# A change to a kernel

A Trainium2 kernel in Tile. Each change is traced through the code before it is run; then its result is given, and at the end why.

## The inputs

The reference program's inputs, by name, type and shape:

~~~text
L0_attn_x: float32 [8, 1024, 256]
L0_attn_Wq: float32 [256, 256]
L0_attn_bq: float32 [256]
L0_attn_Wk: float32 [256, 256]
L0_attn_bk: float32 [256]
L0_attn_Wv: float32 [256, 256]
L0_attn_bv: float32 [256]
L0_attn_Wo: float32 [256, 256]
L0_attn_bo: float32 [256]
L0_ffn_w_freq_real: float32 [256, 256]
L0_ffn_w_freq_imag: float32 [256, 256]
L0_ffn_bias: float32 [256]
L1_attn_W_kqv: float32 [256, 768]
L1_attn_m: float32 [16, 1, 1]
L1_ffn_ln1_weight: float32 [256]
L1_ffn_ln1_bias: float32 [256]
L1_ffn_ln2_weight: float32 [256]
L1_ffn_ln2_bias: float32 [256]
L1_ffn_qkv_weight: float32 [512, 256]
L1_ffn_proj_weight: float32 [256, 256]
L1_ffn_router_weight: float32 [256, 8]
L1_ffn_moe_w1: float32 [8, 256, 1024]
L1_ffn_moe_w2: float32 [8, 1024, 256]
~~~

## The kernel

This version passes the check below. Parts that the changes do not touch are left out, as marked.

~~~python
# ... lines 1 to 3 stand in the diff
from concourse import mybir
from concourse.masks import make_identity
from concourse._compat import with_exitstack
F32 = mybir.dt.float32
BF16 = mybir.dt.bfloat16
I32 = mybir.dt.int32
AF = mybir.ActivationFunctionType
ALU = mybir.AluOpType
AX = mybir.AxisListType
PSUM = bass.MemoryType.PSUM
DRAM = bass.MemoryType.DRAM
P = 128
EPS = 1e-5
# ... lines 17 to 49 left out
):
    nc = tc.nc
    N, S, D = x.shape
    H = m1.shape[1] * 4
    HD = D // H
    E, _, F = w1.shape
    NB = S // P
    NT = N * NB
    CAP = -(-(N * S * 2 * 5) // (E * 4))
    GS = 512 if CAP % 512 == 0 else P
    SH = min(S, 512)
    TG = min(NB, 4)
    NHG = H // 4
    ctx.enter_context(nc.allow_non_contiguous_dma(reason="small parameter layouts"))
    const = ctx.enter_context(tc.tile_pool(name="const", bufs=1))
    dram = ctx.enter_context(tc.tile_pool(name="dram", bufs=1, space=DRAM))
    small = ctx.enter_context(tc.tile_pool(name="small", bufs=4))
    def big(name):
        return bigs[-1].tile([P, 1024], F32, tag="big", name=name)
    quarters, bigs = [], []
    def quarter(name):
        return quarters[-1].tile([P, 512], F32, tag="s", name=name)
    xmid = dram.tile([N * S, D], F32, tag="xmid", name="xmid")
# ... lines 73 to 76 left out
    def load_col(ap, name, pool=const):
        t = pool.tile([P, 2], F32, tag=name, name=name)
        nc.gpsimd.dma_start(out=t, in_=ap.rearrange("(c p) -> p c", p=P))
        return t
    def load_row(ap, name, width, pool=const):
        t = pool.tile([P, width], F32, tag=name, name=name)
        nc.gpsimd.dma_start(out=t, in_=ap.partition_broadcast(P))
# ... lines 84 to 90 stand in the diff
    wq_s = load_w(wq0, "wq_s", D, early)
    wo_s = load_w(wo0, "wo_s", D, early)
    wqk_s = early.tile([P, 2, 2, 512], F32, tag="wqk_s", name="wqk_s")
    nc.scalar.dma_start(out=wqk_s, in_=wqk1.rearrange("(c p) t f -> p c t f", p=P))
    wv1_s = load_w(wv1, "wv1_s", D, early)
    bq_c = load_col(bq0, "bq_c", early)
    bk_c = load_col(bk0, "bk_c", early)
    bv_c = load_col(bv0, "bv_c", early)
    bo_r = load_row(bo0, "bo_r", D, early)
    fb_r = load_row(fbias, "fb_r", D, early)
    m_c = early.tile([P, NHG], F32, tag="m_c", name="m_c")
    nc.gpsimd.dma_start(out=m_c, in_=m1)
    kpos = early.tile([P, S], F32, tag="kpos", name="kpos")
    nc.sync.dma_start(out=kpos, in_=pos[0])
    qpos = early.tile([P, S], F32, tag="qpos", name="qpos")
    nc.sync.dma_start(out=qpos, in_=pos[1])
# ... lines 107 to 111 left out
    ident = const.tile([P, P], F32, tag="ident", name="ident")
    make_identity(nc, ident)
    mhalf = const.tile([P, max(N, NB)], F32, tag="mhalf", name="mhalf")
    nc.gpsimd.memset(mhalf, -0.5)
    ident_h = early.tile([P, P], BF16, tag="ident_h", name="ident_h")
    nc.vector.tensor_copy(out=ident_h, in_=ident)
    masks = []
    for name, way in (("late_keys", 1), ("early_queries", -1)):
# ... lines 120 to 132 left out
        masks.append(t)
# ... lines 134 to 138 left out
    for e in range(E):
        nc.sync.dma_start(
            out=xg[e * CAP : (e + 1) * CAP, :].rearrange("(p r) d -> p r d", p=P),
            in_=zero.unsqueeze(1).to_broadcast([P, CAP // P, D]),
        )
    state = {"flip": 0}
    def evacuate(dst, src):
        state["flip"] ^= 1
        if state["flip"]:
            nc.vector.tensor_copy(out=dst, in_=src)
        else:
            nc.scalar.copy(out=dst, in_=src)
    def evacuate_affine(dst, src, w, b):
        state["flip"] ^= 1
        if state["flip"]:
            nc.vector.tensor_scalar(
                out=dst, in0=src, scalar1=w, scalar2=b, op0=ALU.mult, op1=ALU.add
            )
        else:
            nc.scalar.activation(dst, src, AF.Identity, bias=b, scale=w)
    def transpose_blocks(dst, src, nblk, name, affine=None):
        for c in range(2):
            for j0 in range(0, nblk, 4):
                jn = min(4, nblk - j0)
                pt = quarter(f"{name}_{c}_{j0}")
                for j in range(jn):
                    nc.tensor.transpose(
                        pt[:, j * P : (j + 1) * P],
                        src[:, j0 + j, c * P : (c + 1) * P],
                        ident,
                    )
                d = dst[:, c, j0 * P : (j0 + jn) * P]
                if affine is None:
                    evacuate(d, pt[:, : jn * P])
                else:
                    w, b = affine
                    evacuate_affine(d, pt[:, : jn * P], w[:, c : c + 1], b[:, c : c + 1])
    def layernorm(outs, ins, name):
        g = len(ins)
        st = small.tile([P, g, 6], F32, tag="ln_st", name=f"{name}_st", padded_shape=[P, 8, 6])
        mv = small.tile([P, g, 2], F32, tag="ln_mv", name=f"{name}_mv", padded_shape=[P, 8, 2])
        rs = small.tile([P, g], F32, tag="ln_rs", name=f"{name}_rs", padded_shape=[P, 8])
        for i in range(g):
            nc.vector.bn_stats(out=st[:, i, :], in_=ins[i])
            nc.vector.bn_aggr(out=mv[:, i, :], in_=st[:, i, :])
        nc.gpsimd.tensor_scalar(
            out=rs, in0=mv[:, :, 1], scalar1=EPS, scalar2=None, op0=ALU.add
        )
        nc.gpsimd.tensor_tensor(out=rs, in0=rs, in1=mhalf[:, :g], op=ALU.pow)
        for i in range(g):
            nc.vector.tensor_scalar(
                out=outs[i],
                in0=ins[i],
                scalar1=mv[:, i, 0:1],
                scalar2=rs[:, i : i + 1],
                op0=ALU.subtract,
                op1=ALU.mult,
            )
    def token_matmul(ps, lhs_t, j0, jn, rhs, width=D):
        for j in range(jn):
            for c in range(2):
                nc.tensor.matmul(
                    ps[:, j * width : (j + 1) * width],
                    lhsT=lhs_t[:, c, (j0 + j) * P : (j0 + j + 1) * P],
                    rhs=rhs[:, c, :],
                    start=(c == 0),
                    stop=(c == 1),
                )
    def feature_matmul(ps, rhs_t, w, o0):
        for s0 in range(0, S, SH):
            for c in range(2):
                nc.tensor.matmul(
                    ps[:, s0 : s0 + SH],
                    lhsT=w[:, c, o0 : o0 + P],
                    rhs=rhs_t[:, c, s0 : s0 + SH],
                    start=(c == 0),
                    stop=(c == 1),
                )
    weff = early.tile([P, 2, D], F32, tag="weff", name="weff")
    with tc.tile_pool(name="dftp", bufs=1) as dp:
# ... lines 219 to 224 left out
        for t, terms in enumerate((((0, 0), (1, 1)), ((1, 0), (0, 2)))):
            for kc in range(2):
                pt = quarter(f"dft_{t}_{kc}")
# ... lines 228 to 239 left out
        for dc in range(2):
# ... lines 241 to 248 left out
                        start=(n_mm == 0),
                        stop=(n_mm == 3),
                    )
                    n_mm += 1
            nc.vector.tensor_copy(out=weff[:, dc, :], in_=pt[:, :D])
    VE = 32
    with (
# ... lines 256 to 263 stand in the diff
        tc.tile_pool(name="outs", bufs=2) as outp,
# ... lines 265 to 272 stand in the diff
            t = valp.tile([P, NB, H, VE], F32, tag=f"vv{u}", name=f"vv{u}")
            nc.gpsimd.memset(t, 0.0)
            nc.gpsimd.memset(t[:, :, :, HD : HD + 1], 1.0)
            vvs.append(t)
            t = valp.tile([P, NB, P], F32, tag=f"nm{u}", name=f"nm{u}")
            nc.gpsimd.memset(t, 0.0)
            nms.append(t)
# ... lines 280 to 443 stand in the diff
                (0, ((3, 0), (2, 0), (1, 0), (0, 0))),
                (512, ((7, 0), (7, 1), (6, 0), (5, 0), (4, 0), (6, 1), (5, 1), (4, 1))),
            )
# ... lines 447 to 453 stand in the diff
            diag = k0 + kn == (i + 1) * P
            for u in range(2):
                r0 = 32 * (2 * pair + u)
                nc.tensor.matmul(
                    ps[:, u, :kn],
                    lhsT=qt[r0 : r0 + 32, i * P : (i + 1) * P],
                    rhs=kt[r0 : r0 + 32, k0 : k0 + kn],
# ... lines 461 to 463 left out
            def rest():
# ... lines 465 to 467 left out
                    )
                nc.vector.tensor_reduce(
                    out=mxs[g % 2][:, i, 2 * pair : 2 * pair + 2, half],
                    in_=ps[:, :, :kn],
                    axis=AX.X,
                    op=ALU.max,
# ... lines 474 to 492 stand in the diff
                in1=qt[:, i0 * P : (i0 + 4) * P],
# ... lines 494 to 500 stand in the diff
            diag = kb * P >= q0
            for u in range(2):
                r0 = 32 * (2 * pair + u)
                nc.tensor.matmul(
                    st[:, u, :w],
                    lhsT=kt[r0 : r0 + 32, kb * P : (kb + 1) * P],
                    rhs=qt1[r0 : r0 + 32, q0 + off : q0 + 512],
# ... lines 508 to 510 left out
            pT = ptp.tile([P, 2, 512], F32, tag="pT", name=f"pT{n}_{g}_{q0}_{kb}_{pair}")
            def rest():
# ... lines 513 to 516 left out
                nc.scalar.activation(pT[:, :, :w], st[:, :, :w], AF.Exp)
            return pT, rest
        pvs = {}
        def products(n, g, q0, kb, tiles):
            if kb == 0:
                pvs[n, g, q0] = ps_pv.tile([P, 512], F32, tag="pv", name=f"pv{n}_{g}_{q0}")
            pv, vv = pvs[n, g, q0], vvs[n % 2]
            off = max(0, kb * P - q0)
            for hh in range(4):
                nc.tensor.matmul(
                    pv[32 * hh : 32 * hh + 32, off:512],
                    lhsT=vv[:, kb, 4 * g + hh, :],
                    rhs=tiles[hh // 2][:, hh % 2, : 512 - off],
                    start=(kb == 0),
# ... lines 531 to 537 stand in the diff
            po = quarter(f"po{n}_{g}_{q0}")
            for k in range(4):
# ... lines 540 to 545 stand in the diff
            ah = outp.tile([P, 4, 4, HD], F32, tag="ah", name=f"ah{n}_{g}_{q0}")
            nc.vector.tensor_tensor(
                out=ah,
                in0=po4[:, :, :, :HD],
# ... lines 550 to 555 stand in the diff
                out=xh_, in0=xh_, in1=ah.rearrange("p i h d -> p i (h d)"), op=ALU.add
# ... lines 557 to 572 stand in the diff
                    rests = []
                    if cur:
                        tiles[pair], r = weights(*cur, q0, kb, 1 - pair)
                        rests.append(r)
                    if nxt:
# ... lines 578 to 617 stand in the diff
    wqkv_s = load_w(wqkv, "wqkv_s", 512)
    wproj_s = load_w(wproj, "wproj_s", D)
    xpool = ctx.enter_context(tc.tile_pool(name="xres", bufs=1))
    xh = []
    for j in range(NB):
        t = xpool.tile([P, N, D], F32, tag=f"x{j}", name=f"xh{j}")
        nc.sync.dma_start(
            out=t, in_=xmid.rearrange("(n j p) d -> j p n d", j=NB, p=P)[j]
        )
        xh.append(t)
    logits = const.tile([P, N, NB, E], F32, tag="logits", name="logits")
    route = ctx.enter_context(tc.tile_pool(name="route", bufs=1))
# ... lines 630 to 632 left out
    with ExitStack() as disp:
        xmp = disp.enter_context(tc.tile_pool(name="xm", bufs=1))
        xm = [
            xmp.tile([P, N, D], F32, tag=f"xm{j}", name=f"xm{j}") for j in range(NB)
        ]
        with (
            tc.tile_pool(name="lT", bufs=2) as ltp,
            tc.tile_pool(name="qd", bufs=2) as qdp,
            tc.tile_pool(name="prod", bufs=2) as prp,
            tc.tile_pool(name="sc", bufs=1) as scp,
        ):
            QH = 4
            for j in range(NB):
                here = [xh[j][:, n, :] for n in range(N)]
                mine = [xm[j][:, n, :] for n in range(N)]
                layernorm(mine, here, f"ln1_{j}")
# ... lines 649 to 651 left out
                kv = qdp.tile([P, N, D], F32, tag="kv", name=f"kv{j}")
                for s0 in range(0, N, 2):
                    ps = big(f"qkv{j}_{s0}")
                    for s in range(2):
                        for c in range(2):
                            nc.tensor.matmul(
                                ps[:, s * 512 : (s + 1) * 512],
                                lhsT=lT[:, c, (s0 + s) * P : (s0 + s + 1) * P],
# ... lines 660 to 664 left out
                    nc.scalar.copy(out=qq[:, s0 : s0 + 2, :], in_=ps3[:, :, :D])
                    nc.scalar.copy(out=kv[:, s0 : s0 + 2, :], in_=ps3[:, :, D:])
                def by_kv(a):
                    return a.rearrange("p s (g r d) -> p s g r d", r=2, d=HD)
                kv4 = kv.rearrange("p s (t g d) -> p s t g d", t=2, d=HD)
                keys, values = kv4[:, :, 0], kv4[:, :, 1]
                sc = scp.tile([P, N, N, H], F32, tag="sc", name=f"sc{j}")
                nc.gpsimd.memset(sc, NEG * HD**0.5)
                for b in range(N):
                    for s0 in range(b, N, QH):
                        sn = min(QH, N - s0)
                        pr = prp.tile([P, QH, D], F32, tag="pr", name=f"pr{j}_{b}_{s0}")
                        for r in range(2):
                            nc.vector.tensor_tensor(
                                out=by_kv(pr[:, :sn, :])[:, :, :, r, :],
                                in0=by_kv(qq[:, s0 : s0 + sn, :])[:, :, :, r, :],
                                in1=keys[:, s0 - b : s0 - b + sn],
                                op=ALU.mult,
                            )
                        nc.vector.tensor_reduce(
                            out=sc[:, b, s0 : s0 + sn, :],
                            in_=pr[:, :sn, :].rearrange("p s (h d) -> p s h d", d=HD),
                            axis=AX.X,
                            op=ALU.add,
# ... lines 689 to 694 left out
                nc.vector.tensor_tensor(
                    out=scf,
                    in0=scf,
                    in1=mx.unsqueeze(1).to_broadcast([P, N, N * H]),
                    op=ALU.subtract,
                )
                nc.scalar.activation(scf, scf, AF.Exp, scale=1.0 / HD**0.5)
                nc.vector.tensor_reduce(
                    out=mx, in_=sc.rearrange("p b s h -> p (s h) b"), axis=AX.X, op=ALU.add
                )
                nc.vector.reciprocal(out=mx, in_=mx)
                nc.vector.tensor_tensor(
                    out=scf,
                    in0=scf,
                    in1=mx.unsqueeze(1).to_broadcast([P, N, N * H]),
                    op=ALU.mult,
                )
                acc = qdp.tile([P, N, D], F32, tag="qa", name=f"acc{j}")
                for b in range(N):
                    for s0 in range(b, N, QH):
                        sn = min(QH, N - s0)
                        if b == 0:
                            pr = acc[:, s0 : s0 + sn, :]
                        else:
                            pr = prp.tile([P, QH, D], F32, tag="pr", name=f"pa{j}_{b}_{s0}")
                            pr = pr[:, :sn, :]
                        for r in range(2):
                            nc.gpsimd.tensor_tensor(
                                out=by_kv(pr)[:, :, :, r, :],
                                in0=values[:, s0 - b : s0 - b + sn],
# ... lines 725 to 771 left out
        with tc.tile_pool(name="rt", bufs=1) as rt:
# ... lines 773 to 786 left out
            before = rt.tile([P, P], F32, tag="before", name="before")
# ... lines 788 to 912 left out
    with (
        tc.tile_pool(name="we", bufs=2) as we,
        tc.tile_pool(name="xe", bufs=3) as xe,
        tc.tile_pool(name="he", bufs=2) as he,
# ... lines 917 to 958 left out
    with tc.tile_pool(name="yg", bufs=8) as yg:
        outv = out.rearrange("n (j p) d -> j p n d", p=P)
        for j in range(NB):
            blocks = [xh[j][:, n, :] for n in range(N)]
# ... lines 963 to 985 left out
def _laid_out(inputs):
    import numpy as np
    g = {k: np.ascontiguousarray(v) for k, v in inputs.items()}
    D = g["L0_attn_Wq"].shape[0]
    H = g["L1_attn_m"].shape[0]
    HD = D // H
# ... lines 992 to 994 left out
    S = g["L0_attn_x"].shape[1]
    at = np.arange(S)
# ... lines 997 to 1052 left out
~~~

## The check

Each version is built for the chip and then run in the instruction-level simulator with its race detector on. The run must end, and the outputs must be finite and agree with the reference within bounds. A version can fail by a data race, a semaphore race, a deadlock, NaN or inf, wrong values, a read of memory that it has not written, or a refusal by the build. The simulator fills memory that was never written with NaN and refuses most reads of bytes that still belong to an earlier tile. Tile gives a tile its slot at its first write; tiles of one tag take their slots in the order in which the code first writes them, while other ready work may be reordered; a deadlock over slots is found when the kernel is built. The race detector takes semaphore waits and drains, with what follows from them, as order. Queue order serves between TensorE's matmuls and transposes, except in the row-tile case below; on another engine it does not order a compute instruction's write after an earlier compute instruction's read, whatever the distance. It also counts as data races, when nothing orders them, two engines on one PSUM bank and 32-partition quadrant, reads included; two matmuls from different row tiles of one tiling mode into one bank and quadrant; and two Pool instructions in which different Q7 cores both read or both write the same 16 partitions, the cores being counted from each operand's start partition. A wait on an engine's compute instruction covers its earlier compute instructions. Most reads of SBUF or PSUM bytes last written under another tensor's name are refused, padding included.

## Change 1, to the kernel above

~~~diff
--- before.py
+++ after.py
@@ -1,3 +1,4 @@
+from collections import deque
 from contextlib import ExitStack
 import concourse.bass as bass
 import concourse.tile as tile
@@ -84,7 +85,6 @@
         return t
     first = ExitStack()
     quarters.append(first.enter_context(tc.tile_pool(name="ps_s1", bufs=1, space=PSUM)))
-    bigs.append(first.enter_context(tc.tile_pool(name="ps_b1", bufs=1, space=PSUM)))
     early = first.enter_context(tc.tile_pool(name="early", bufs=1))
     wk_s = load_w(wk0, "wk_s", D, early)
     wv_s = load_w(wv0, "wv_s", D, early)
@@ -256,8 +256,9 @@
         tc.tile_pool(name="xr", bufs=2) as xrp,
         tc.tile_pool(name="xT", bufs=2) as xtp,
         tc.tile_pool(name="rows", bufs=4) as rows,
+        tc.tile_pool(name="halves", bufs=3) as halves,
         tc.tile_pool(name="keys", bufs=6) as keyp,
-        tc.tile_pool(name="query", bufs=5) as queryp,
+        tc.tile_pool(name="query", bufs=4) as queryp,
         tc.tile_pool(name="query1", bufs=2) as query1p,
         tc.tile_pool(name="vals", bufs=1) as valp,
         tc.tile_pool(name="pT", bufs=4) as ptp,
@@ -265,8 +266,11 @@
         tc.tile_pool(name="stat", bufs=2) as stat,
         tc.tile_pool(name="ps_st", bufs=1, space=PSUM) as ps_st,
         tc.tile_pool(name="ps_mx", bufs=1, space=PSUM) as ps_mx,
+        tc.tile_pool(name="ps_bank", bufs=2, space=PSUM) as ps_bank,
         tc.tile_pool(name="ps_pv", bufs=1, space=PSUM) as ps_pv,
-        tc.manual_schedule(engines={nc.tensor.engine}),
+        tc.manual_schedule(
+            engines={nc.tensor.engine, nc.scalar.engine, nc.vector.engine, nc.gpsimd.engine}
+        ),
     ):
         vvs, nms, mxs = [], [], []
         for u in range(2):
@@ -280,164 +284,325 @@
             t = valp.tile([P, NB, 4, 2], F32, tag=f"mx{u}", name=f"mx{u}")
             nc.gpsimd.memset(t, -3.0e38)
             mxs.append(t)
-        def row(name):
-            return rows.tile([P, 1024], F32, tag="row", name=name)[:, :S]
-        def elu(ps, bias, name):
-            z = row(f"{name}_z")
-            nc.scalar.activation(z, ps[:, :S], AF.Identity, bias=bias)
-            e = row(f"{name}_e")
-            nc.vector.tensor_scalar(out=e, in0=z, scalar1=0.0, scalar2=None, op0=ALU.min)
-            nc.scalar.activation(e, e, AF.Exp)
-            nc.vector.scalar_tensor_tensor(
-                out=z, in0=e, scalar=-1.0, in1=z, op0=ALU.add, op1=ALU.max
-            )
-            return z
+        queue = {e: deque() for e in ("SP", "PE", "ACT", "DVE", "POOL")}
+        now = [0]
+        class Task:
+            def __init__(self, engine, cost, fn, needs=()):
+                self.engine, self.cost, self.fn, self.needs = engine, cost, fn, list(needs)
+                self.step = None
+                queue[engine].append(self)
+            def ready(self):
+                return all(
+                    t.step is not None and (t.engine == self.engine or t.step < now[0])
+                    for t in self.needs
+                )
+        class Done:
+            engine, step = None, None
+        def issue(budget):
+            now[0] += 1
+            for e, q in queue.items():
+                spent = 0.0
+                while q and spent < budget[e] and q[0].ready():
+                    t = q.popleft()
+                    t.fn()
+                    t.step = now[0]
+                    spent += t.cost
+        class Ring:
+            def __init__(self, pool, tag, shape, bufs):
+                self.pool, self.tag, self.shape, self.bufs = pool, tag, shape, bufs
+                self.uses = []
+            def take(self, name):
+                use = Use(self, name)
+                self.uses.append(use)
+                if len(self.uses) > self.bufs:
+                    use.free = self.uses.pop(0).readers
+                return use
+        class Use:
+            def __init__(self, ring, name):
+                self.ring, self.name, self.tile = ring, name, None
+                self.free, self.readers = [], []
+            def get(self):
+                if self.tile is None:
+                    r = self.ring
+                    self.tile = r.pool.tile(r.shape, F32, tag=r.tag, name=self.name)
+                return self.tile
+        norms = Ring(stat, "norms", [P, 4, 9], 4)
+        sumr = Ring(stat, "sums", [P, 4], 4)
+        xr = Ring(xrp, "x", [P, NB, D], 2)
+        bank = Ring(ps_bank, "bank", [P, 512], 2)
+        row = Ring(rows, "row", [P, 1024], 4)
+        half_row = Ring(halves, "half", [P, 512], 3)
+        tall = Ring(xtp, "xT", [P, 2, S], 2)
+        keyr = Ring(keyp, "keys", [P, 1024], 6)
+        queryr = Ring(queryp, "query", [P, 1024], 4)
         xs, keys, queries, queries1 = {}, {}, {}, {}
+        def norm_tasks(xn, name, needs):
+            out = []
+            for j0 in range(0, NB, 4):
+                use = norms.take(f"{name}_{j0}")
+                stats = []
+                for i in range(4):
+                    def stat_(i=i, j0=j0, use=use):
+                        t = use.get()
+                        nc.vector.bn_stats(out=t[:, i, 0:6], in_=xn.get()[:, j0 + i, :])
+                        nc.vector.bn_aggr(out=t[:, i, 6:8], in_=t[:, i, 0:6])
+                    stats.append(Task("DVE", 0.57, stat_, needs[j0 + i] + use.free))
+                def root(use=use):
+                    t = use.get()
+                    rs = t[:, :, 8]
+                    nc.gpsimd.tensor_scalar(
+                        out=rs, in0=t[:, :, 7], scalar1=EPS, scalar2=None, op0=ALU.add
+                    )
+                    nc.gpsimd.tensor_tensor(out=rs, in0=rs, in1=mhalf[:, :4], op=ALU.pow)
+                r = Task("POOL", 2.0, root, stats)
+                for i in range(4):
+                    def apply(i=i, j0=j0, use=use):
+                        b = xn.get()[:, j0 + i, :]
+                        nc.gpsimd.tensor_scalar(
+                            out=b,
+                            in0=b,
+                            scalar1=use.get()[:, i, 6:7],
+                            scalar2=use.get()[:, i, 8:9],
+                            op0=ALU.subtract,
+                            op1=ALU.mult,
+                        )
+                    out.append([Task("POOL", 0.4, apply, [r])])
+                    use.readers += out[-1]
+            return out
+        def transpose_tasks(xn, name, needs):
+            use = tall.take(name)
+            made = []
+            for j0 in range(0, NB, 4):
+                made.append([])
+                for c in range(2):
+                    ps = bank.take(f"{name}_{c}_{j0}")
+                    def turn(ps=ps, c=c, j0=j0):
+                        for j in range(4):
+                            nc.tensor.transpose(
+                                ps.get()[:, j * P : (j + 1) * P],
+                                xn.get()[:, j0 + j, c * P : (c + 1) * P],
+                                ident,
+                            )
+                    t = Task("PE", 0.66, turn, ps.free + sum(needs[j0 : j0 + 4], []))
+                    def out(ps=ps, c=c, j0=j0):
+                        nc.scalar.copy(
+                            out=use.get()[:, c, j0 * P : (j0 + 4) * P], in_=ps.get()
+                        )
+                    t = Task("ACT", 0.58, out, [t, *use.free])
+                    ps.readers.append(t)
+                    made[-1].append(t)
+            return use, made
+        def feature_tasks(ps, s0, use, weight, needs):
+            for c in range(2):
+                def mm(c=c):
+                    nc.tensor.matmul(
+                        ps.get(),
+                        lhsT=weight(c),
+                        rhs=use.get()[:, c, s0 : s0 + 512],
+                        start=(c == 0),
+                        stop=(c == 1),
+                    )
+                t = Task("PE", 0.87, mm, ps.free + needs)
+                use.readers.append(t)
+            return t
+        def token_tasks(ps, j0, use, weight, needs):
+            for j in range(2):
+                def mm(j=j):
+                    for c in range(2):
+                        nc.tensor.matmul(
+                            ps.get()[:, j * D : (j + 1) * D],
+                            lhsT=use.get()[:, c, (j0 + j) * P : (j0 + j + 1) * P],
+                            rhs=weight[:, c, :],
+                            start=(c == 0),
+                            stop=(c == 1),
+                        )
+                t = Task("PE", 0.87, mm, ps.free + needs)
+                use.readers.append(t)
+            return t
+        def elu_tasks(name, use, made, w, bias, hc):
+            z, e = row.take(f"{name}_z"), row.take(f"{name}_e")
+            parts = []
+            for s0 in range(0, S, 512):
+                ps = bank.take(f"{name}_{s0}")
+                t = feature_tasks(
+                    ps, s0, use, lambda c: w[:, c, hc * P : (hc + 1) * P], made[s0 // 512]
+                )
+                def out(ps=ps, s0=s0):
+                    nc.scalar.activation(
+                        z.get()[:, s0 : s0 + 512], ps.get(), AF.Identity, bias=bias
+                    )
+                t = Task("ACT", 0.6, out, [t, *z.free])
+                ps.readers.append(t)
+                parts.append(t)
+            def low():
+                nc.vector.tensor_scalar(
+                    out=e.get(), in0=z.get(), scalar1=0.0, scalar2=None, op0=ALU.min
+                )
+            t = Task("DVE", 0.7, low, parts + e.free)
+            t = Task("ACT", 1.05, lambda: nc.scalar.activation(e.get(), e.get(), AF.Exp), [t])
+            def join():
+                nc.vector.scalar_tensor_tensor(
+                    out=z.get(), in0=e.get(), scalar=-1.0, in1=z.get(), op0=ALU.add, op1=ALU.max
+                )
+            return z, e, Task("DVE", 1.23, join, [t])
         def pre(n):
-            xn = xrp.tile([P, NB, D], F32, tag="x", name=f"x{n}")
-            nc.sync.dma_start(out=xn, in_=x[n].rearrange("(j p) d -> p j d", p=P))
-            xs[n] = xn
-            blocks = [xn[:, j, :] for j in range(NB)]
-            xT = xtp.tile([P, 2, S], F32, tag="xT", name=f"xTa{n}")
-            transpose_blocks(xT, xn, NB, f"ta{n}")
-            yield
-            vT = xtp.tile([P, 2, S], F32, tag="xT", name=f"vT{n}")
+            xs[n] = xn = xr.take(f"x{n}")
+            def load():
+                nc.sync.dma_start(out=xn.get(), in_=x[n].rearrange("(j p) d -> p j d", p=P))
+            made = [[Task("SP", 1.0, load, xn.free)]] * NB
+            xT, made = transpose_tasks(xn, f"xTa{n}", made)
+            vT = tall.take(f"vT{n}")
+            v_made = []
             for hc in range(2):
-                sums = stat.tile([P, 2], F32, tag="sums", name=f"sums{n}_{hc}")
-                ps = big(f"k{n}_{hc}")
-                feature_matmul(ps, xT, wk_s, hc * P)
-                kf = elu(ps, bk_c[:, hc : hc + 1], f"k{n}_{hc}")
-                kk = row(f"kk{n}_{hc}")
-                nc.vector.tensor_scalar(
-                    out=kk,
-                    in0=kf,
-                    scalar1=1.0,
-                    scalar2=None,
-                    op0=ALU.add,
-                    op1=ALU.add,
-                    accum_out=sums[:, 0:1],
-                )
-                yield
-                ps = big(f"v{n}_{hc}")
-                feature_matmul(ps, xT, wv_s, hc * P)
-                nc.vector.scalar_tensor_tensor(
-                    out=kf,
-                    in0=ps[:, :S],
-                    scalar=bv_c[:, hc : hc + 1],
-                    in1=kk,
-                    op0=ALU.add,
-                    op1=ALU.mult,
-                    accum_out=sums[:, 1:2],
-                )
-                yield
-                ps = big(f"q{n}_{hc}")
-                feature_matmul(ps, xT, wq_s, hc * P)
-                qf = elu(ps, bq_c[:, hc : hc + 1], f"q{n}_{hc}")
-                nc.vector.tensor_scalar(out=qf, in0=qf, scalar1=1.0, scalar2=None, op0=ALU.add)
-                z = row(f"zz{n}_{hc}")
-                nc.vector.tensor_scalar(
-                    out=z,
-                    in0=qf,
-                    scalar1=sums[:, 0:1],
-                    scalar2=1e-6,
-                    op0=ALU.mult,
-                    op1=ALU.add,
-                )
-                nc.vector.reciprocal(out=z, in_=z)
-                nc.vector.scalar_tensor_tensor(
-                    out=vT[:, hc, :],
-                    in0=qf,
-                    scalar=sums[:, 1:2],
-                    in1=z,
-                    op0=ALU.mult,
-                    op1=ALU.mult,
-                )
-                yield
-            for j0 in range(0, NB, TG):
-                ps = big(f"o{n}_{j0}")
-                token_matmul(ps, vT, j0, TG, wo_s)
-                g = rows.tile([P, 1024], F32, tag="row", name=f"g{n}_{j0}")
-                g3 = g[:, : TG * D].rearrange("p (j d) -> p j d", d=D)
-                nc.vector.tensor_tensor(
-                    out=g3,
-                    in0=ps[:, : TG * D].rearrange("p (j d) -> p j d", d=D),
-                    in1=bo_r.unsqueeze(1).to_broadcast([P, TG, D]),
-                    op=ALU.add,
-                )
-                nc.scalar.activation(g[:, : TG * D], g[:, : TG * D], AF.Gelu_apprx_tanh)
-                nc.gpsimd.tensor_tensor(
-                    out=xn[:, j0 : j0 + TG, :], in0=xn[:, j0 : j0 + TG, :], in1=g3, op=ALU.add
-                )
-                yield
-            layernorm(blocks, blocks, f"lna{n}")
-            yield
-            xT = xtp.tile([P, 2, S], F32, tag="xT", name=f"xTb{n}")
-            transpose_blocks(xT, xn, NB, f"tb{n}")
-            yield
-            for j0 in range(0, NB, TG):
-                ps = big(f"f{n}_{j0}")
-                token_matmul(ps, xT, j0, TG, weff)
-                g = rows.tile([P, 1024], F32, tag="row", name=f"fg{n}_{j0}")
-                g3 = g[:, : TG * D].rearrange("p (j d) -> p j d", d=D)
-                nc.vector.tensor_tensor(
-                    out=g3,
-                    in0=ps[:, : TG * D].rearrange("p (j d) -> p j d", d=D),
-                    in1=fb_r.unsqueeze(1).to_broadcast([P, TG, D]),
-                    op=ALU.add,
-                )
-                nc.gpsimd.tensor_tensor(
-                    out=xn[:, j0 : j0 + TG, :], in0=xn[:, j0 : j0 + TG, :], in1=g3, op=ALU.add
-                )
-                yield
-            layernorm(blocks, blocks, f"lnb{n}")
-            yield
-            xT = xtp.tile([P, 2, S], F32, tag="xT", name=f"xTc{n}")
-            transpose_blocks(xT, xn, NB, f"tc{n}")
-            yield
-            vv = vvs[n % 2]
-            for j0 in range(0, NB, TG):
-                ps = big(f"vv{n}_{j0}")
-                token_matmul(ps, xT, j0, TG, wv1_s)
-                nc.scalar.copy(
-                    out=vv[:, j0 : j0 + TG, :, :HD],
-                    in_=ps[:, : TG * D].rearrange("p (j h d) -> p j h d", j=TG, d=HD),
-                )
-                yield
+                sums = sumr.take(f"sums{n}_{hc}")
+                z, e, t = elu_tasks(f"k{n}_{hc}", xT, made, wk_s, bk_c[:, hc : hc + 1], hc)
+                def plus(z=z, e=e, sums=sums):
+                    nc.scalar.activation(
+                        e.get(), z.get(), AF.Identity, bias=1.0, accum_out=sums.get()[:, 0:1]
+                    )
+                kk = Task("ACT", 1.25, plus, [t, *sums.free])
+                kv = []
+                for s0 in range(0, S, 512):
+                    ps = bank.take(f"v{n}_{hc}_{s0}")
+                    t = feature_tasks(
+                        ps, s0, xT, lambda c, hc=hc: wv_s[:, c, hc * P : (hc + 1) * P], made[s0 // 512]
+                    )
+                    def times(ps=ps, s0=s0, z=z, e=e, sums=sums, hc=hc):
+                        nc.vector.scalar_tensor_tensor(
+                            out=z.get()[:, s0 : s0 + 512],
+                            in0=ps.get(),
+                            scalar=bv_c[:, hc : hc + 1],
+                            in1=e.get()[:, s0 : s0 + 512],
+                            op0=ALU.add,
+                            op1=ALU.mult,
+                            accum_out=sums.get()[:, 1 + s0 // 512 : 2 + s0 // 512],
+                        )
+                    t = Task("DVE", 0.8, times, [t, kk])
+                    ps.readers.append(t)
+                    kv.append(t)
+                z.readers += kv
+                e.readers += kv
+                def total(sums=sums):
+                    u = sums.get()
+                    nc.gpsimd.tensor_tensor(
+                        out=u[:, 3:4], in0=u[:, 1:2], in1=u[:, 2:3], op=ALU.add
+                    )
+                kv = Task("POOL", 0.2, total, kv)
+                z, e, t = elu_tasks(f"q{n}_{hc}", xT, made, wq_s, bq_c[:, hc : hc + 1], hc)
+                def plus(z=z):
+                    nc.gpsimd.tensor_scalar(
+                        out=z.get(), in0=z.get(), scalar1=1.0, scalar2=None, op0=ALU.add
+                    )
+                def scaled(z=z, e=e, sums=sums):
+                    nc.gpsimd.tensor_scalar(
+                        out=e.get(),
+                        in0=z.get(),
+                        scalar1=sums.get()[:, 0:1],
+                        scalar2=1e-6,
+                        op0=ALU.mult,
+                        op1=ALU.add,
+                    )
+                t = Task("POOL", 1.12, plus, [t])
+                zz = Task("POOL", 1.12, scaled, [t, kk])
+                for s0 in range(0, S, 256):
+                    def over(s0=s0, e=e):
+                        r = e.get()[:, s0 : s0 + 256]
+                        nc.vector.reciprocal(out=r, in_=r)
+                    r = Task("DVE", 1.65, over, [zz])
+                for s0 in range(0, S, 512):
+                    def value(s0=s0, z=z, e=e, sums=sums, hc=hc):
+                        nc.vector.scalar_tensor_tensor(
+                            out=vT.get()[:, hc, s0 : s0 + 512],
+                            in0=z.get()[:, s0 : s0 + 512],
+                            scalar=sums.get()[:, 3:4],
+                            in1=e.get()[:, s0 : s0 + 512],
+                            op0=ALU.mult,
+                            op1=ALU.mult,
+                        )
+                    t = Task("DVE", 0.69, value, [r, kv, *vT.free])
+                    v_made.append(t)
+                    for u in (z, e, sums):
+                        u.readers.append(t)
+            def added(name, use, weight, bias, needs, gelu):
+                out = []
+                for j0 in range(0, NB, 2):
+                    ps = bank.take(f"{name}{n}_{j0}")
+                    g = half_row.take(f"{name}g{n}_{j0}")
+                    t = token_tasks(ps, j0, use, weight, needs)
+                    def shifted(ps=ps, g=g):
+                        nc.vector.tensor_tensor(
+                            out=g.get().rearrange("p (j d) -> p j d", d=D),
+                            in0=ps.get().rearrange("p (j d) -> p j d", d=D),
+                            in1=bias.unsqueeze(1).to_broadcast([P, 2, D]),
+                            op=ALU.add,
+                        )
+                    t = Task("DVE", 0.69, shifted, [t, *g.free])
+                    ps.readers.append(t)
+                    if gelu:
+                        def act(g=g):
+                            nc.scalar.activation(g.get(), g.get(), AF.Gelu_apprx_tanh)
+                        t = Task("ACT", 0.58, act, [t])
+                    def plus(g=g, j0=j0):
+                        nc.gpsimd.tensor_tensor(
+                            out=xn.get()[:, j0 : j0 + 2, :],
+                            in0=xn.get()[:, j0 : j0 + 2, :],
+                            in1=g.get().rearrange("p (j d) -> p j d", d=D),
+                            op=ALU.add,
+                        )
+                    t = Task("POOL", 1.2, plus, [t])
+                    g.readers.append(t)
+                    out += [[t], [t]]
+                return out
+            made = added("o", vT, wo_s, bo_r, v_made, True)
+            made = norm_tasks(xn, f"lna{n}", made)
+            xT, made = transpose_tasks(xn, f"xTb{n}", made)
+            made = added("f", xT, weff, fb_r, made[0] + made[1], False)
+            made = norm_tasks(xn, f"lnb{n}", made)
+            xT, made = transpose_tasks(xn, f"xTc{n}", made)
+            for j0 in range(0, NB, 2):
+                ps = bank.take(f"vv{n}_{j0}")
+                t = token_tasks(ps, j0, xT, wv1_s, made[j0 // 4])
+                def out(ps=ps, j0=j0):
+                    nc.scalar.copy(
+                        out=vvs[n % 2][:, j0 : j0 + 2, :, :HD],
+                        in_=ps.get().rearrange("p (j h d) -> p j h d", j=2, d=HD),
+                    )
+                t = Task("ACT", 0.6, out, [t])
+                ps.readers.append(t)
             for g in range(NHG):
+                keys[n, g], queries[n, g] = keyr.take(f"kt{n}_{g}"), queryr.take(f"qt{n}_{g}")
                 for t in (1, 0):
-                    ps = big(f"qk{n}_{t}_{g}")
-                    for s0 in range(0, S, SH):
-                        for c in range(2):
-                            nc.tensor.matmul(
-                                ps[:, s0 : s0 + SH],
-                                lhsT=wqk_s[:, c, t, g * P : (g + 1) * P],
-                                rhs=xT[:, c, s0 : s0 + SH],
-                                start=(c == 0),
-                                stop=(c == 1),
-                            )
-                    if t == 0:
-                        qt = queryp.tile([P, 1024], F32, tag="query", name=f"qt{n}_{g}")
-                        nc.vector.scalar_tensor_tensor(
-                            out=qt[:, :S],
-                            in0=qpos,
-                            scalar=m_c[:, g : g + 1],
-                            in1=ps[:, :S],
-                            op0=ALU.mult,
-                            op1=ALU.add,
-                        )
-                        queries[n, g] = qt
-                    else:
-                        kt = keyp.tile([P, 1024], F32, tag="keys", name=f"kt{n}_{g}")
-                        nc.vector.scalar_tensor_tensor(
-                            out=kt[:, :S],
-                            in0=ps[:, :S],
-                            scalar=1.0 / D**0.5,
-                            in1=kpos,
-                            op0=ALU.mult,
-                            op1=ALU.add,
-                        )
-                        keys[n, g] = kt
-                    yield
+                    dst = keys[n, g] if t else queries[n, g]
+                    for s0 in range(0, S, 512):
+                        ps = bank.take(f"qk{n}_{t}_{g}_{s0}")
+                        mm = feature_tasks(
+                            ps,
+                            s0,
+                            xT,
+                            lambda c, t=t, g=g: wqk_s[:, c, t, g * P : (g + 1) * P],
+                            made[s0 // 512],
+                        )
+                        def out(ps=ps, s0=s0, t=t, g=g, dst=dst):
+                            if t:
+                                nc.vector.scalar_tensor_tensor(
+                                    out=dst.get()[:, s0 : s0 + 512],
+                                    in0=ps.get(),
+                                    scalar=1.0 / D**0.5,
+                                    in1=kpos[:, s0 : s0 + 512],
+                                    op0=ALU.mult,
+                                    op1=ALU.add,
+                                )
+                            else:
+                                nc.vector.scalar_tensor_tensor(
+                                    out=dst.get()[:, s0 : s0 + 512],
+                                    in0=qpos[:, s0 : s0 + 512],
+                                    scalar=m_c[:, g : g + 1],
+                                    in1=ps.get(),
+                                    op0=ALU.mult,
+                                    op1=ALU.add,
+                                )
+                        ev = Task("DVE", 0.69, out, [mm, *dst.free])
+                        ps.readers.append(ev)
         PIECES = [
             ((q0, kb), mx)
             for q0, order in (
@@ -447,7 +612,7 @@
             for kb, mx in enumerate(order)
         ]
         def maxima(n, g, i, half, pair):
-            kt, qt = keys[n, g], queries[n, g]
+            kt, qt = keys[n, g].get(), queries[n, g].get()
             k0 = 512 * half
             kn = min(512, (i + 1) * P - k0)
             ps = ps_mx.tile([P, 2, 512], F32, tag="mx", name=f"s{n}_{g}_{i}_{half}_{pair}")
@@ -474,19 +639,22 @@
                 )
             return rest
         def shift(n, g, i0):
-            nm, qt = nms[g % 2], queries[n, g]
+            nm, qt = nms[g % 2], queries[n, g].get()
             if i0 == 0:
                 queries1[n, g] = query1p.tile([P, 1024], F32, tag="query1", name=f"qu{n}_{g}")
             qt1 = queries1[n, g]
+            yield
             nc.vector.tensor_reduce(
                 out=nm[:, i0 : i0 + 4, :].rearrange("p i (h e) -> p i h e", e=32)[:, :, :, HD],
                 in_=mxs[g % 2][:, i0 : i0 + 4],
                 axis=AX.X,
                 op=ALU.max,
             )
+            yield
             pt = quarter(f"nt{n}_{g}_{i0}")
             for k in range(4):
                 nc.tensor.transpose(pt[:, k * P : (k + 1) * P], nm[:, i0 + k, :], ident)
+            yield
             nc.vector.tensor_tensor(
                 out=qt1[:, i0 * P : (i0 + 4) * P],
                 in0=pt,
@@ -494,7 +662,7 @@
                 op=ALU.add,
             )
         def weights(n, g, q0, kb, pair):
-            kt, qt1 = keys[n, g], queries1[n, g]
+            kt, qt1 = keys[n, g].get(), queries1[n, g]
             off = max(0, kb * P - q0)
             w = 512 - off
             st = ps_st.tile([P, 2, 512], F32, tag="st", name=f"st{n}_{g}_{q0}_{kb}_{pair}")
@@ -531,7 +699,7 @@
                     stop=(kb == q0 // P + 3),
                 )
         def close(n, g, q0):
-            xn, pv = xs[n], pvs.pop((n, g, q0))
+            xn, pv = xs[n].get(), pvs.pop((n, g, q0))
             o = outp.tile([P, 512], F32, tag="o", name=f"ov{n}_{g}_{q0}")
             nc.scalar.copy(out=o, in_=pv)
             yield
@@ -540,6 +708,7 @@
                 nc.tensor.transpose(
                     po[:, k * P : (k + 1) * P], o[:, k * P : (k + 1) * P], ident
                 )
+            yield
             po4 = po.rearrange("p (i h e) -> p i h e", h=4, e=VE)
             rs = stat.tile([P, 4, 4], F32, tag="rsum", name=f"rs{n}_{g}_{q0}")
             nc.vector.reciprocal(out=rs, in_=po4[:, :, :, HD])
@@ -550,6 +719,7 @@
                 in1=rs.unsqueeze(3).to_broadcast([P, 4, 4, HD]),
                 op=ALU.mult,
             )
+            yield
             i0 = q0 // P
             xh_ = xn[:, i0 : i0 + 4, g * 4 * HD : (g + 1) * 4 * HD]
             nc.gpsimd.tensor_tensor(
@@ -557,16 +727,21 @@
             )
         def after(n):
             xn = xs.pop(n)
-            blocks = [xn[:, j, :] for j in range(NB)]
-            layernorm(blocks, blocks, f"lnc{n}")
-            nc.sync.dma_start(
-                out=xmid[n * S : (n + 1) * S, :].rearrange("(j p) d -> p j d", p=P), in_=xn
-            )
-        def drain(steps):
-            for _ in steps:
-                pass
-        def run(cur, nxt, ahead, share):
-            waiting, closing, done = [], iter(()), 0.0
+            made = norm_tasks(xn, f"lnc{n}", [[]] * NB)
+            def store():
+                nc.sync.dma_start(
+                    out=xmid[n * S : (n + 1) * S, :].rearrange("(j p) d -> p j d", p=P),
+                    in_=xn.get(),
+                )
+            xn.readers.append(Task("SP", 1.0, store, sum(made, [])))
+        SHARE = {"SP": 9.0, "PE": 0.8, "ACT": 0.7, "DVE": 0.9, "POOL": 1.5}
+        AMPLE = {"SP": 9.0, "PE": 9.0, "ACT": 9.0, "DVE": 9.0, "POOL": 9.0}
+        staged, waiting = [], []
+        def advance():
+            for s_ in list(staged):
+                if next(s_, 0) == 0:
+                    staged.remove(s_)
+        def run(cur, nxt, last):
             tiles = {}
             for k, ((q0, kb), (i, half)) in enumerate(PIECES):
                 for pair in range(2):
@@ -578,40 +753,44 @@
                         rests.append(maxima(*nxt, i, half, pair))
                     for r in rests:
                         r()
-                    if pair == 0:
-                        next(closing, None)
-                        if waiting:
-                            products(*waiting.pop(0))
-                            if k == 4:
-                                closing = close(*cur, 0)
-                                next(closing)
-                    else:
+                    advance()
+                    if pair == 0 and waiting:
+                        w = waiting.pop(0)
+                        products(*w)
+                        if w[3] == w[2] // P + 3:
+                            staged.append(close(*w[:3]))
+                            next(staged[-1])
+                    elif pair == 1:
                         if cur:
                             waiting.append((*cur, q0, kb, (tiles[1], tiles[0])))
-                        if nxt and k == 5:
-                            shift(*nxt, 0)
-                    done += share / 24
-                    while done >= 1:
-                        next(ahead, None)
-                        done -= 1
-            if nxt:
-                shift(*nxt, 4)
-            if cur:
-                products(*waiting.pop(0))
-                for _ in close(*cur, 512):
-                    pass
-        for _ in pre(0):
-            pass
-        run(None, (0, 0), iter(()), 0)
+                        if nxt and k in (3, 11):
+                            staged.append(shift(*nxt, 0 if k == 3 else 4))
+                            next(staged[-1])
+                    if cur and cur[1] == 0 and k == 3 and pair == 0:
+                        if cur[0] > 0:
+                            after(cur[0] - 1)
+                        if cur[0] + 1 < N:
+                            pre(cur[0] + 1)
+                    behind = len(queue["PE"]) > last - (2 * k + pair)
+                    issue({**SHARE, "PE": 1.7} if behind else SHARE)
+        def drain():
+            while any(queue.values()):
+                issue(AMPLE)
+        pre(0)
+        drain()
+        run(None, (0, 0), 0)
         for n in range(N):
-            ahead = pre(n + 1) if n + 1 < N else iter(())
             for g in range(NHG):
                 if g == NHG - 1:
-                    for _ in ahead:
-                        pass
+                    drain()
                 nxt = (n, g + 1) if g + 1 < NHG else (n + 1, 0)
-                run((n, g), nxt if nxt[0] < N else None, ahead, 10 if g < NHG - 1 else 0)
-            after(n)
+                run((n, g), nxt if nxt[0] < N else None, 24 * (NHG - 1 - g))
+        products(*waiting.pop(0))
+        staged.append(close(N - 1, NHG - 1, 512))
+        while staged:
+            advance()
+        after(N - 1)
+        drain()
     first.close()
     quarters.append(ctx.enter_context(tc.tile_pool(name="ps_s2", bufs=2, space=PSUM)))
     bigs.append(ctx.enter_context(tc.tile_pool(name="ps_b2", bufs=2, space=PSUM)))
~~~

### Trace

1. Hunks, in order.
- Import of `deque`.
- `ps_b1` (one `big` slot, 2 banks) is removed, so `bigs` is empty until `ps_b2`.
- New SBUF pool `halves` (3 × [P,512]); `query` goes from 5 to 4 bufs.
- New PSUM pool `ps_bank` (2 × [P,512]); `manual_schedule` now covers PE, ACT, DVE and POOL.
- `pre` becomes Tasks on per-engine queues with Rings (`norms` 4, `sums` 4, `x` 2, `bank` 2, `row` 4, `half` 3, `xT` 2, `keys` 6, `query` 4); arithmetic moves to ACT and POOL.
- `maxima` and `weights` use `.get()`.
- `shift` and `close` gain yields; both use `quarter` (`ps_s1`, bufs 1).
- `after` becomes Tasks; `run` is rewritten, and `shift(nxt,0)` moves from k==5 to k==3.

2. Sizes. `PIECES` has kb 0..3 for q0=0 and 0..7 for q0=512, so S=1024 and NB=8. D=256 follows from two chunks of 128. The rings for `keys` and `query` and `VE=32` fit HD=16, H=16, NHG=4.

3. PSUM: `ps_s1` 1 + `ps_st` 2 + `ps_mx` 2 + `ps_bank` 2 + `ps_pv` 1 = 8 banks, the same as before with `ps_b1`. SBUF gains 6 KiB (`halves`), loses 4 KiB (`query`), and `norms` is small. The total cannot be formed. `big` is no longer called in the first phase of the printed code; lines 219-248 are partly left out.

4. Do ring depths match pool depths? `norms` and `sumr` are Rings of 4 on `stat`, which has `bufs=2`. So `use.free` guards only the use four back, while the slot comes from the use two back. With fixed order on every engine, does a first write precede a reader of the tile two back?
- `sums`: use (n,hc) is first written by ACT `plus` (`kk`). Two back is (n-1,hc), whose last readers are `value` tasks of `pre(n-1)`, all emitted by a `drain()` before `pre(n)` is queued. Closed.
- `norms`: each `norm_tasks` takes two uses (j0=0,4), exactly the 2 slots. `lnb` stats need `added("f")`, which follows `xTb`, which needs the `lna` applies. Closed for that pair.
- `lnc(n-1)` is queued by `after` just before `pre(n+1)`. Its applies sit in the POOL queue ahead of `total`; the `lna(n+1)` stats need POOL `plus` tasks later in that FIFO. The applies are therefore emitted first. `lnb(n)` was drained before `lnc(n-1)`'s successor is queued. No slot cycle arises.

5. `keys` and `query` Uses never get readers, so `dst.free` is empty and emission is gated only by position.
- `keys` has 6 slots: kt(n+1,0) and kt(n+1,1) fit beside four of n. kt(n+1,2) takes the slot of kt(n,0), last read in run (n,0). kt(n+1,3) takes that of kt(n,1), last read by `weights` in run (n,1).
- `query` has 4 slots: qt(n+1,g) reuses qt(n,g). It is read by `maxima` and `shift` in run (n,g-1), with `shift(...,4)` staged at k=11 and finished three `advance` calls into run (n,g).
- qt(n+1,3) needs the last stage of `shift(n,3,4)`: staged at k=11, pair 1 of run (n,2), its DVE add is emitted at the third `advance` of run (n,3).
- `drain()` runs at `g == NHG - 1`, before run (n,3). It empties every queue, including the DVE task that writes qt(n+1,3).

6. Follow that for n=0 (N>1). The order of `queryp.tile` calls is qt(0,0..3) in the first drain, then qt(1,0..3). qt(1,3) is the eighth tile in 4 slots, and it needs a free slot at its first write.
- At the drain before run (0,3), the other live tiles are qt(1,0), qt(1,1), qt(1,2), read only from run (0,3) onward, and qt(0,3).
- qt(0,3) is still to be read. In run (0,2), nxt=(0,3); at k=11, pair 1: `staged.append(shift(*nxt, 4)); next(staged[-1])`. That `next` stops at the first `yield`, before any instruction. `advance()` for this iteration has already been called, and `issue` does not advance.
- `run` returns, then `drain()` emits all remaining tasks. The `scalar_tensor_tensor` writing qt(1,3) is at the latest emitted here, on DVE.
- Only afterwards does run (0,3) call `advance()` and emit `nc.vector.tensor_tensor(out=qt1..., in1=qt[:, i0*P:(i0+4)*P])` on DVE, reading qt(0,3).
- All four slots are thus held by tiles with readers later in the DVE's order: qt(0,3) by that add, qt(1,0..2) by later `shift` adds. The write of qt(1,3) waits for a release; every release waits for DVE instructions placed behind that write.

7. Does anything close it? The old code had 5 `query` bufs, ran `shift(*nxt, 4)` whole at the end of `run`, and fixed the order on PE only. All three are gone: `bufs=4`, the staged shift, and `nc.vector.engine` in `manual_schedule`. `Ring.take` sets `use.free = self.uses.pop(0).readers`, but no line appends to the readers of a query Use, and class `Done` is never used. The diff shows every changed line of `maxima`, `shift` and `weights`, and none adds a reader. The definition of `manual_schedule` is not printed; its use here, with hand-made issue order, holds the listed engines to code order. Even with freer DVE order, the cycle would only open if that order were not kept. On the printed lines, the cycle stands.

8. Is an earlier fault met in Python or the build?
- `shift` at k==3, pair 1: maxima for i=3,2,1,0 are emitted by then, so `mxs` is complete. At k=11, pieces 4..11 cover i=4..7 in both halves.
- `weights` at run start has q0=0 and reads `qt1[:, 0:512]`, made by `shift(...,0)`. Columns 512+ are read from k=4, after the three advances. Fine.
- `quarter` with one slot: shift(…,4) transposes at advance 2 and reads at advance 3. `close(prev,512)` is staged at k=0 pair 0, transposes at k=0 pair 1 and reads at k=1 pair 0. Both transposes fall in the same `advance` (number 2): `nt` first, as it was staged first, then `po`. `po` needs the slot, released by the DVE add of `nt` at advance 3. That add depends only on the `nt` transposes and earlier DVE work. Earlier DVE work is the maxima reduce of k=1 pair 0, emitted before advance 3, which needs PE matmuls emitted after the `po` transposes. PE blocks on `po`, DVE blocks on the reduce, and the add sits behind it. With `nxt` set, this is a second cycle, first in run (0,1). In run (0,0) no `close` is pending, because run (None) queues nothing in `waiting`.
- Operands: POOL tasks touch SBUF only; each DVE op has at most one PSUM tensor input. `bias=1.0` with `accum_out` on ACT rests on builder lines that are not printed.

9. Data hazards. Tile orders accesses within tiles, the bank tiles are whole banks, and `after(n-1)` at k==3 follows the last stage of `close(n-1,3,512)` at k=1. `sums` columns 0..3 are each written before being read. `vvs[n % 2]` alternates with n. None of this is reached if the build stops.

10. Weighing. Two slot cycles follow from the printed order: the single `quarter` slot at the start of run (0,1), and the four `query` slots at the drain before run (0,3). Both are independent of timing once the four engines keep code order, and a slot deadlock is found at build time, ahead of any simulation. A refusal for SBUF space or the ACT bias is possible but unsupported by the printed lines. The forecast is a deadlock reported by the build.

Verdict before the run: it deadlocks (chance of passing: 7 in 100).

### Result

The version deadlocked.

~~~text
DeadlockException: Deadlock detected!
Tile x2_2884 (needed by I-2885, InstDMACopy from kernel.py::451) is waiting for a slot of tag 'x' of pool 'xr' (bufs=2); all of that tag's slots are held by x0_251, x1_890.
Tile po0_0_0_949 (needed by I-950, InstMatmult from kernel.py::708) is waiting for a slot of tag 's' of pool 'ps_s1' (bufs=1); all of that tag's slots are held by nt0_1_0_944.
If the tiles on a line above must be live at the same time, raise bufs= for their tag or give some of them another tag.
  line 1228, in kernel: with tile.TileContext(nc) as tc:
~~~

## Trying a fix

In the second line `po0_0_0` wants the one `ps_s1` slot held by `nt0_1_0`. In run (0,0), `shift(0,1,0)` is staged at k=3, pair 1, and `close(0,0,0)` at k=4, pair 0. Both transpose in the `advance` of k=4, pair 1; the add that frees `nt` comes one `advance` later, behind a `maxima` reduce whose matmuls follow the `po` transposes. Step 8 has this cycle, but for the pair at 512. The added yields and fixed DVE order set it off. `x2` waiting for `x0` is a consequence. `close` must transpose one stage later; PSUM has no spare bank. Step 6's query cycle is separate and comes later: `Done` must mark the end of each query's reads, and `drain` must advance that shift. Five query slots would cost 4 KiB.

~~~diff
--- before.py
+++ after.py
@@ -572,4 +572,5 @@
             for g in range(NHG):
                 keys[n, g], queries[n, g] = keyr.take(f"kt{n}_{g}"), queryr.take(f"qt{n}_{g}")
+                queries[n, g].readers.append(Done())
                 for t in (1, 0):
                     dst = keys[n, g] if t else queries[n, g]
@@ -662,4 +663,6 @@
                 op=ALU.add,
             )
+            if i0 == 4:
+                queries[n, g].readers[0].step = now[0]
         def weights(n, g, q0, kb, pair):
             kt, qt1 = keys[n, g].get(), queries1[n, g]
@@ -703,4 +706,5 @@
             o = outp.tile([P, 512], F32, tag="o", name=f"ov{n}_{g}_{q0}")
             nc.scalar.copy(out=o, in_=pv)
+            yield
             yield
             po = quarter(f"po{n}_{g}_{q0}")
@@ -776,4 +780,5 @@
         def drain():
             while any(queue.values()):
+                advance()
                 issue(AMPLE)
         pre(0)
~~~

At both meetings the shift, staged first, now emits its add before `close` transposes, in the same `advance`. The last close ends at k=2, before `after` at k=3. The query write waits for `Done`, and three passes of `drain` set it, so the loop ends. No memory is added. The remaining risks are key slots gated by position alone, SBUF space that cannot be totalled, and races or wrong values that the deadlock hid. Chance of passing: 80 in 100.

The patched version passed the check.

The pass confirms that the slot cycles are gone from the build and that the outputs agree in the simulator; the patched version was not run on a chip. For the check it cures the fault, giving up one `advance` in `close`. "`close` must transpose one stage later" is too strong: removing the `yield` before the add in `shift` would also do. The `Done` and `drain` hunks were not tested alone; key slots still rest on position.

## Why change 1 failed

The rule that decides comes from the message and the check's terms: a tile's first write waits for a free slot. With PE and DVE both held to code order, the last reader of a one-slot tile must not stand behind an instruction that depends on the next tile's first write, or on anything that its engine issues after that write. Here the add of `nt` stood behind a `maxima` reduce whose matmuls follow the `po` transposes. The kernel before the change had no `yield` between either tile's transposes and their readers, and listed PE alone.

The query slots of step 6 fall under the same rule. Five slots and a `shift` run whole had protected them.

On a chip. The build stops while the instructions are being ordered, so no program exists and nothing reaches a chip.

The trace in hindsight. Step 8 decided it, with the right mechanism at a later place. False in step 8, taken as the place where the one-slot cycle first closes: "first in run (0,1). In run (0,0) no `close` is pending". `close(0,0,0)` is staged at k=4, pair 0 of run (0,0). Step 10 repeats it: "at the start of run (0,1)"; the first cycle is inside run (0,0).

Steps 7 and 8 rested on the unprinted `manual_schedule`; the deadlock agrees with that reading. The query cycle of step 6 is not in the message, and no run showed it alone. The doubts on SBUF space and `bias=1.0` did not decide: the patched version leaves the pools and that activation as they were, and it passed.

To carry over. When `yield`s split a one-slot PSUM tile's write from its reader and several engines are held to code order, list every point where two staged generators overlap, mid-run as well as at run boundaries. It is enough that the first tile's last reader is emitted before the second tile of the tag is written. Where it is emitted later, check that nothing ahead of it on its engine waits for that write or for work queued behind it.
